# A change to a kernel

A Trainium2 kernel in raw Bass. Each change is traced through the code before it is run; then its result is given, and at the end why.

## The inputs

From the reference program:

~~~python
kernel_name = 'mk_decoder_postln_d1_seqx_r8_f8f59e'
~~~

The reference program's inputs, by name, type and shape:

~~~text
x: float32 [16, 100, 128]
ctx_1024: float32 [16, 1444, 128]
fside_Bx16_0: float32 [16, 16]
L0_attn_g_norm: float32 [128]
L0_attn_w_qkv: float32 [128, 384]
L0_attn_b_qkv: float32 [384]
L0_attn_w_proj: float32 [128, 128]
L0_attn_b_proj: float32 [128]
L0_xattn_ln1_w: float32 [128]
L0_xattn_ln1_b: float32 [128]
L0_xattn_ln2_w: float32 [128]
L0_xattn_ln2_b: float32 [128]
L0_xattn_Wq: float32 [128, 1024]
L0_xattn_Wkv: float32 [128, 2048]
L0_xattn_Wout: float32 [1024, 128]
L0_ffn_w_q: float32 [128, 2048]
L0_ffn_bn_gamma: float32 [2048]
L0_ffn_bn_beta: float32 [2048]
L0_ffn_keys: float32 [8, 32, 2, 128]
L0_ffn_down_embed: float32 [1024, 128]
L0_ffn_up_embed: float32 [1024, 128]
~~~

## The kernel

This version passes the check below. Parts that the changes do not touch are left out, as marked.

~~~python
from contextlib import ExitStack
import concourse.bass as bass
from concourse import mybir
F32 = mybir.dt.float32
F16 = mybir.dt.float16
BF16 = mybir.dt.bfloat16
U32 = mybir.dt.uint32
ALU = mybir.AluOpType
ACT = mybir.ActivationFunctionType
AX_X = mybir.AxisListType.X
P = 128
B, S, D = 16, 100, 128
NT = B * S
G = 4
NG = B // G
T = 1444
TF = T // P
TR = T - TF * P
NTILE = TF + 1
H, DH = 16, 64
HQ = H * S
PW = NTILE * P
NM = (HQ + P - 1) // P
LN3 = 1.0986122886681098
ATT_SCALE = LN3 / float(D) ** 0.5
EPS_RMS, EPS = 1e-6, 1e-5
QA_SCALE = 64.0
HEADROOM = 6.0
FH, KEYS, KD, NE = 8, 32, 128, 1024
NB = 2 * FH
def front(nc, a, m, ps):
    with ExitStack() as ctx:
        def sb(name, shape, dt=F32):
            return ctx.enter_context(nc.sbuf_tensor(name, shape, dt))
        def sem(name):
            return ctx.enter_context(nc.semaphore(name))
# ... lines 37 to 62 left out
        nb = sb("nb", [S, B])
# ... lines 64 to 112 left out
        def bank(k, parts, shape):
            names = " ".join("abc"[: len(shape)])
            n = 1
            for s in shape:
                n *= s
            v = ps[0:parts, k, 0:n]
            if len(shape) == 1:
                return v
            return v.rearrange(f"p ({names}) -> p {names}", **dict(zip("abc", shape)))
        first = Batch(None, 0)
        @block.sync
        def _(sp):
# ... lines 125 to 140 left out
            sp.dma_start(w_proj[:, :], a["L0_attn_w_proj"]).then_inc(ld_att, 16)
            sp.dma_start(bp_row[:, :], a["L0_attn_b_proj"].rearrange("d a -> a d").to_broadcast([S, D])).then_inc(ld_att, 16)
            sp.dma_start(w2_col[:, :], a["L0_xattn_ln2_w"]).then_inc(ld_att, 16)
            sp.dma_start(b2_col[:, :], a["L0_xattn_ln2_b"]).then_inc(ld_att, 16)
            ld = [(wk_t, a["wk_t"].rearrange("(h c) d -> c h d", c=DH)),
                  (wq_t, a["wq_t"].rearrange("(h c) d -> c h d", c=DH)),
                  (wv_t, a["wv_t"].rearrange("(h c) d -> c h d", c=DH)),
                  (wout, a["L0_xattn_Wout"].rearrange("(h c) n -> c h n", c=DH))]
            sp.dma_start(w1_row[:, :], a["L0_xattn_ln1_w"].rearrange("d a -> a d").to_broadcast([DH, D])).then_inc(ld_fold, 16)
            sp.dma_start(b1_row[:, :], a["L0_xattn_ln1_b"].rearrange("d a -> a d").to_broadcast([DH, D])).then_inc(ld_fold, 16)
            for dst, src in ld:
                sp.dma_start(dst[:, :, :], src).then_inc(ld_fold, 16)
            sp.dma_start(side[:, :, :].rearrange("p b h -> p (b h)"),
                         a["fside_Bx16_0"].rearrange("b h -> (b h)").rearrange("(a n) -> a n", a=1).to_broadcast([D, B * H])).then_inc(ld_side, 16)
            context_load(sp, cx, a, first.next())
        LD_ATT, LD_FOLD = 16 * 19, 16 * 6
        @block.gpsimd
        def _(pool):
# ... lines 159 to 171 left out
            pool.tensor_tensor(out=wk_t[:, :, :], in0=wk_t[:, :, :],
                               in1=w1_row[:, :].rearrange("c (a d) -> c a d", a=1).to_broadcast([DH, H, D]), op=ALU.mult).then_inc(kmul_done, 1)
            context_rstd(pool, cx, nhalf, first)
            pool.wait_ge(kmul_done, 1)
            pool.memset(wk_f[:, :, 0:1], 0.0).then_inc(kfold_done, 1)
            pool.tensor_tensor(out=wk_f[:, :, 1:D], in0=wk_t[:, :, 1:D],
                               in1=wk_t[:, :, 0:1].to_broadcast([DH, H, D - 1]), op=ALU.subtract).then_inc(kfold_done, 1)
            context_lo(pool, cx, first)
            pool.wait_ge(qa_split, 1)
            pool.tensor_tensor(out=qa_lo[:, :, :], in0=qa[:, :, :], in1=qa_hi[:, :, :], op=ALU.subtract).then_inc(qa_split, 1)
            for c in range(NG):
                cs = slice(c * G, (c + 1) * G)
# ... lines 184 to 194 left out
        def _(act):
            def probT_out(c):
                act.wait_ge(pT_ps, c + 1)
                act.activation(probT[:, c * G:(c + 1) * G, :], bank(4 + c, S, (G, S)), ACT.Copy).then_inc(pT_done, 1)
            def oT_out(c):
                act.wait_ge(o_ps, c + 1)
                act.activation(oT[:, c * G * S:(c + 1) * G * S], bank(c, D, (G * S,)), ACT.Identity,
                               bias=b_qkv[:, 2:3]).then_inc(o_done, 1)
            for c in range(NG):
                act.wait_ge(v_ps, c + 1)
                act.activation(v_sb[:, c * G:(c + 1) * G, :], bank(c, S, (G, D)), ACT.Copy).then_inc(v_done, 1)
            context_hi(act, cx, first)
            for c in range(NG):
# ... lines 208 to 217 left out
            act.wait_ge(qa_done, NG)
            act.activation(qa_hi[:, :, :], qa[:, :, :], ACT.Copy).then_inc(qa_split, 1)
            for c in range(NG):
                if c + 1 < NG:
                    probT_out(c + 1)
                oT_out(c)
            for k in range(NG):
                act.wait_ge(w2_ps, k + 1)
                act.activation(w2h[:, 4 * k:4 * k + 4, 0:D], bank(k, D, (4, D)), ACT.Copy).then_inc(w2_done, 1)
            act.wait_ge(kb_ps, 1)
            act.activation(kbar[:, :], bank(0, D, (H,)), ACT.Copy, scale=DH ** -0.5).then_inc(kbar_done, 1)
            for c in range(NG):
                act.wait_ge(rstd2_done, c + 1)
# ... lines 231 to 236 left out
            for c in range(NG):
                cs = slice(c * G * S, (c + 1) * G * S)
                act.wait_ge(ln_done, c + 1)
                act.activation(ln_hi[:, cs], lnT[:, cs], ACT.Copy).then_inc(ln_split, 1)
        @block.vector
        def _(dve):
# ... lines 243 to 253 left out
            dve.tensor_tensor(out=xr[:, :, :], in0=x_tok[:, :, :],
                              in1=rr[:, :].rearrange("s (b a) -> s b a", a=1).to_broadcast([S, B, D]), op=ALU.mult).then_inc(xr_done, 1)
            dve.wait_ge(cx.init_done, 3)
            for part in range(2):
# ... lines 258 to 280 left out
            for c in range(NG):
# ... lines 282 to 284 left out
                dve.wait_ge(mx_done, c + 1)
                dve.tensor_scalar(nb[:, cs], mx[:, cs], -ATT_SCALE, None, ALU.mult).then_inc(nb_done, 1)
            dve.wait_ge(ld_fold, LD_FOLD)
            dve.tensor_tensor(out=wv_f[:, :, :], in0=wv_t[:, :, :],
                              in1=b1_row[:, :].rearrange("c (a d) -> c a d", a=1).to_broadcast([DH, H, D]), op=ALU.mult).then_inc(vmul_done, 1)
            for c in range(NG):
                cs = slice(c * G, (c + 1) * G)
# ... lines 292 to 299 left out
            dve.tensor_tensor(out=wv_t[:, :, :], in0=wv_t[:, :, :],
                              in1=w1_row[:, :].rearrange("c (a d) -> c a d", a=1).to_broadcast([DH, H, D]), op=ALU.mult).then_inc(vmul_done, 1)
            dve.wait_ge(vmul_done, 3)
            dve.tensor_tensor(out=wv_f[:, :, 1:D], in0=wv_t[:, :, 1:D],
                              in1=wv_t[:, :, 0:1].to_broadcast([DH, H, D - 1]), op=ALU.subtract).then_inc(vfold_done, 1)
            dve.tensor_copy(wv_f[:, :, 0:1], vb[:, :].rearrange("c (h a) -> c h a", a=1)).then_inc(vfold_done, 1)
            dve.memset(w2h[:, :, D:D + 1], 0.0).then_inc(vfold_done, 1)
            dve.wait_ge(vfold_done, 3)
            dve.memset(w2h[0:1, :, D:D + 1], 1.0).then_inc(vfold_done, 1)
            def normed(c):
                dve.wait_ge(rstd_done, c + 1)
                for j in range(G):
                    b = c * G + j
                    ins = dve.tensor_scalar(x1[:, b, :], z[:, b, :], mv[:, b, 0:1], rstd[:, b:b + 1], ALU.subtract, ALU.mult)
                ins.then_inc(norm_done, 1)
            def queries_out(c):
                dve.wait_ge(ln_ps, c + 1)
                dve.tensor_scalar(lnT[:, c * G * S:(c + 1) * G * S], bank(4 + c, D, (G * S,)), w2_col[:, 0:1], b2_col[:, 0:1],
                                  ALU.mult, ALU.add).then_inc(ln_done, 1)
# ... lines 319 to 338 left out
            dve.tensor_tensor(out=kb[:, :, :], in0=side[:, :, :],
                              in1=kbar[:, :].rearrange("d (a h) -> d a h", a=1).to_broadcast([D, B, H]), op=ALU.mult).then_inc(side_done, 1)
            for c in range(NG + 1):
                if c < NG:
# ... lines 343 to 349 left out
            def prob_turned(c):
                pe.wait_ge(prob_done, c + 1)
                pe.wait_ge(qa_done, c + 1)
                for j in range(G):
                    last = pe.transpose(bank(4 + c, S, (G, S))[:, j, :], prob[:, c * G + j, :], ident[0:S, 0:S])
                last.then_inc(pT_ps, 1)
            def weighted(c):
                pe.wait_ge(pT_done, c + 1)
                for j in range(G):
                    b = c * G + j
                    last = pe.matmul(bank(c, D, (G, S))[:, j, :], v_sb[:, b, :], probT[:, b, :], start=True, stop=True)
                last.then_inc(o_ps, 1)
            def projected(c):
                pe.wait_ge(o_done, c + 1)
                for j in range(G):
                    b = c * G + j
                    last = pe.matmul(bank(4 + c, S, (G, D))[:, j, :], oT[:, b * S:(b + 1) * S], w_proj[:, :], start=True, stop=True)
                last.then_inc(y_ps, 1)
# ... lines 368 to 421 left out
    def __init__(self, i, off):
        self.i, self.off = i, off
    def val(self, coef, const):
        v = coef * self.off + const
        return v if self.i is None else self.i * (2 * coef) + v
    def next(self, n=1):
        return Batch(self.i, self.off + n)
    def is_last(self):
        return self.i is None and self.off == B - 1
    @property
    def par(self):
        return self.off % 2
    def index(self):
        return self.val(1, 0)
# ... lines 436 to 450 left out
def context_init(pool, c):
    pool.memset(c.xh[:, :, :], 1.0).then_inc(c.init_done, 1)
    for i in range(2):
        pool.memset(c.cmv[i][:, :, :], 1.0).then_inc(c.init_done, 1)
def context_load(sp, c, a, bt):
    src = a["ctx_1024"][bass.ds(bt.index(), 1), :, :].rearrange("a t d -> (a t) d")
    sp.dma_start(c.raw[bt.par][:, 0:TF, :],
                 src[0:TF * P, :].rearrange("(p j) d -> p j d", j=TF)).then_inc(c.ctx_ld[bt.par], 16)
    sp.dma_start(c.raw[bt.par][0:TR, TF, :], src[TF * P:T, :]).then_inc(c.ctx_ld[bt.par], 16)
# ... lines 460 to 482 left out
def context_rstd(pool, c, nhalf, bt):
    pool.wait_ge(c.ctx_stat, bt.val(3, 3))
    if bt.off >= 2:
        pool.wait_ge(c.xh_done, bt.val(1, -1))
    pool.tensor_tensor(out=c.crs[bt.par][:, :], in0=c.cve[:, :], in1=nhalf[:, 0:NTILE], op=ALU.pow).then_inc(c.ctx_rstd, 1)
def context_norm(dve, c, bt, part):
    if part == 0:
        dve.wait_ge(c.ctx_rstd, bt.val(1, 1))
        if bt.off >= 1:
            dve.wait_ge(c.xa_lo_done, bt.val(1, 0))
    for n in range(4 * part, 4 * part + 4):
        r = rows_of(n)
        ins = dve.tensor_scalar(c.xh[0:r, n, 1:D], c.raw[bt.par][0:r, n, 1:D], c.cmv[bt.par][0:r, n, 0:1],
                                c.crs[bt.par][0:r, n:n + 1], ALU.subtract, ALU.mult)
    if part == 2:
        ins.then_inc(c.xh_done, 1)
def context_hi(act, c, bt):
    act.wait_ge(c.xh_done, bt.val(1, 1))
    if bt.off >= 2:
        act.wait_ge(c.pv_done, NM * (bt.off - 1))
    act.activation(c.xa_hi[bt.par][:, :, :], c.xh[:, :, :], ACT.Copy).then_inc(c.xa_hi_done, 1)
def context_lo(pool, c, bt):
    pool.wait_ge(c.xa_hi_done, bt.val(1, 1))
    if bt.off >= 2:
        pool.wait_ge(c.pv_done, NM * (bt.off - 1))
    pool.tensor_tensor(out=c.xa_lo[bt.par][:, :, :], in0=c.xh[:, :, :], in1=c.xa_hi[bt.par][:, :, :],
                       op=ALU.subtract).then_inc(c.xa_lo_done, 1)
def rows_of(n):
    return P if n < TF else TR
LAG = 4
RING = 6
E_BUF, P_BUF, N_BUF = 2, 3, 4
LAST = HQ - (NM - 1) * P
GT = 4
GROUPS = -(-NM // GT)
ALL_TILES = B * NM
POOL_LO = (0, 3, 4, 7)
Q_SLOTS, FIRST_Q_SLOTS = (1, 6, 9, 10), (5, 6, 9, 10)
Y_SLOTS = (8, 12, NM, NM + 3, NM + 4, NM + 5)
Y_HEADS = tuple(tuple(range(h, min(h + 3, H))) for h in range(0, H, 3))
DRAIN = LAG + 3
STAT_SLOTS = (1, 4, 5, 7)
NORM_SLOTS = (9, 10, 11)
def tile_cols(i):
    return slice(i * P, min((i + 1) * P, HQ))
def tile_rows(i):
    return slice(0, P) if i < NM - 1 else slice(P - LAST, P)
def tile_first_query(i):
    return min(i * P, HQ - P)
def lo_of(t):
    b, i = divmod(t, NM)
    pool = b * len(POOL_LO) + sum(k <= i for k in POOL_LO)
    return pool if i in POOL_LO else t + 1 - pool
def jobs_of(t):
    if t < 0:
        return [("q", 0, 0)]
    b, i = divmod(t, NM)
    out = [("q", 0, t + 1)] if t < 3 else []
    for g, s in enumerate(Y_SLOTS):
        if i == s % NM and 0 <= b - s // NM < B:
            out.append(("Y", b - s // NM, g))
    for g, s in enumerate(Q_SLOTS if b else FIRST_Q_SLOTS):
        if i == s and b + 1 < B:
            out.append(("q", b + 1, g))
    return out
JOBS = [j for t in range(-1, ALL_TILES + DRAIN) for j in jobs_of(t)]
def job_number(job):
    return JOBS.index(job)
def taken_of(k):
    return sum(j[0] == JOBS[k][0] for j in JOBS[:k + 1])
def group_end(t):
    return t % NM % GT == GT - 1 or t % NM == NM - 1
def group_number(t):
    return t // NM * GROUPS + t % NM // GT
def cross(nc, a, m, ps):
    with ExitStack() as ctx:
        def sb(name, shape, dt=F32):
            return ctx.enter_context(nc.sbuf_tensor(name, shape, dt))
        def sem(name):
            return ctx.enter_context(nc.semaphore(name))
# ... lines 563 to 571 left out
        nmax, bias = sb("nmax", [P, N_BUF]), sb("bias", [P, N_BUF])
# ... lines 573 to 591 left out
        def score_banks(t):
            k = 3 * (t % 2)
            return ps[:, k:k + 3, :].rearrange("p a c -> p (a c)")
        def value_bank(t):
            cols, at = tile_cols(t % NM), t % NM % GT * P
            return ps[:, 6, at:at + cols.stop - cols.start]
# ... lines 598 to 600 left out
            def turn_context(b, half, made):
                sp.wait_ge(made, b + 1)
                if b >= 2:
                    sp.wait_ge(s_rdy, NM * (b - 1))
                dst, src = ((xT_hi, xa_hi), (xT_lo, xa_lo))[half]
                sp.dma_start_transpose(dst[b % 2][:, :].rearrange("d (n q) -> d n q", q=P),
                                       src[b % 2][:, :, :].rearrange("q n d -> q (n d)")).then_inc(xT_ld, 16)
            def turn_high(t):
                rows = tile_rows(t % NM)
                sp.wait_ge(hi_done, t + 1)
                if t >= RING:
                    sp.wait_ge(pv_done, t - RING + 1)
                sp.dma_start_transpose(pT[:, t % RING, 0:NTILE, 0:rows.stop - rows.start],
                                       p[t % P_BUF][rows, 0, :]).then_inc(pT_hi_ld[t % RING], 16)
            def turn_low(t):
                rows = tile_rows(t % NM)
                sp.wait_ge(lo_pool if t % NM in POOL_LO else lo_dve, lo_of(t))
                sp.dma_start_transpose(pT[:, t % RING, NTILE:2 * NTILE, 0:rows.stop - rows.start],
                                       p[t % P_BUF][rows, 1, :]).then_inc(pT_lo_ld[t % RING], 16)
# ... lines 620 to 636 left out
        def _(pool):
            def current(b):
                if b:
                    pool.wait_ge(q_taken, 4 * b)
                pool.tensor_copy(sc_cur[:, :], sc1[:, b, :])
                pool.tensor_copy(kb_cur[:, :], kb[:, b, :]).then_inc(cur_done, 1)
            def queries_lo(b, g):
                cols = slice(g * 4 * S, (g + 1) * 4 * S)
                pool.wait_ge(q_hi_done, 4 * b + g + 1)
                if b >= 2:
                    pool.wait_ge(s_rdy, NM * (b - 1))
                pool.tensor_tensor(out=q_lo[b % 2][:, cols], in0=q32[:, cols], in1=q_hi[b % 2][:, cols],
                                   op=ALU.subtract).then_inc(q_lo_done, 1)
            def low_half(t):
                rows = tile_rows(t % NM)
                pool.wait_ge(hi_done, t + 1)
                if t >= P_BUF:
                    pool.wait_ge(pT_lo_ld[(t - P_BUF) % RING], 16 * ((t - P_BUF) // RING + 1))
                pool.tensor_tensor(out=p[t % P_BUF][rows, 1, 0:T], in0=e32[t % E_BUF][rows, :], in1=p[t % P_BUF][rows, 0, 0:T],
                                   op=ALU.subtract).then_inc(lo_pool, 1)
            def y_rstd_pow(b):
                pool.wait_ge(y_norm, 4 * b + 3)
                pool.tensor_tensor(out=yrs[:, :], in0=yve[:, :], in1=nhalf[0:S, 0:1], op=ALU.pow).then_inc(y_rstd, 1)
# ... lines 660 to 683 left out
        def _(act):
            def exponent(t):
                rows = tile_rows(t % NM)
                act.wait_ge(bias_done, t + 1)
                if t >= E_BUF:
                    act.wait_ge(lo_pool if (t - E_BUF) % NM in POOL_LO else lo_dve, lo_of(t - E_BUF))
                act.activation(e32[t % E_BUF][rows, :], score_banks(t)[rows, 0:T], ACT.Exp,
                               bias=bias[rows, t % N_BUF:t % N_BUF + 1]).then_inc(e_done, 1)
            def high_half(t):
                rows = tile_rows(t % NM)
                if t >= P_BUF:
                    act.wait_ge(pT_hi_ld[(t - P_BUF) % RING], 16 * ((t - P_BUF) // RING + 1))
                act.wait_ge(e_done, t + 1)
                act.activation(p[t % P_BUF][rows, 0, 0:T], e32[t % E_BUF][rows, :], ACT.Copy).then_inc(hi_done, 1)
            def take_values(t):
                b, i = divmod(t, NM)
                act.wait_ge(pv_done, t + 1)
                if b and i < GT:
                    act.wait_ge(job_rdy, job_number(("Y", b - 1, len(Y_SLOTS) - 1)) + 1)
                cols = slice(i // GT * GT * P, tile_cols(i).stop)
                act.activation(uT[:, cols], ps[:, 6, 0:cols.stop - cols.start], ACT.Copy).then_inc(u_done, 1)
            def take_queries(b, g):
                act.wait_ge(cur_done, b + 1)
                if b:
                    act.wait_ge(q_lo_done, 4 * (b - 1) + g + 1)
                act.wait_ge(job_rdy, job_number(("q", b, g)) + 1)
                for j in range(4):
                    h = 4 * g + j
                    ins = act.activation(q32[:, h * S:(h + 1) * S], job_bank[:, j * S:(j + 1) * S], ACT.Identity,
                                         bias=kb_cur[:, h:h + 1], scale=sc_cur[:, h:h + 1])
                ins.then_inc(q_taken, 1)
            def queries_hi(b, g):
                cols = slice(g * 4 * S, (g + 1) * 4 * S)
                if b >= 2:
                    act.wait_ge(s_rdy, NM * (b - 1))
                act.wait_ge(q_taken, 4 * b + g + 1)
                act.activation(q_hi[b % 2][:, cols], q32[:, cols], ACT.Copy).then_inc(q_hi_done, 1)
            take_queries(0, 0)
            queries_hi(0, 0)
# ... lines 723 to 739 left out
        def _(dve):
            def maximum(t):
                rows, k = tile_rows(t % NM), t % N_BUF
                dve.wait_ge(s_rdy, t + 1)
                if t >= N_BUF:
                    dve.wait_ge(e_done, t - N_BUF + 1)
                dve.tensor_reduce(nmax[rows, k:k + 1], score_banks(t)[rows, 0:T], AX_X, ALU.max, negate=True).then_inc(max_done, 1)
                dve.wait_ge(max_done, t + 1)
                dve.tensor_scalar(bias[rows, k:k + 1], nmax[rows, k:k + 1], HEADROOM, None, ALU.add).then_inc(bias_done, 1)
            def low_half(t):
                rows = tile_rows(t % NM)
                dve.wait_ge(hi_done, t + 1)
                if t >= P_BUF:
                    dve.wait_ge(pT_lo_ld[(t - P_BUF) % RING], 16 * ((t - P_BUF) // RING + 1))
                dve.tensor_tensor(out=p[t % P_BUF][rows, 1, 0:T], in0=e32[t % E_BUF][rows, :], in1=p[t % P_BUF][rows, 0, 0:T],
                                  op=ALU.subtract).then_inc(lo_dve, 1)
            def take_heads(b, g):
                hs = Y_HEADS[g]
# ... lines 758 to 779 left out
            def layer_norm(b):
                dve.wait_ge(y_rstd, b + 1)
                dve.tensor_scalar(x2[:, b, :], acc[:, :], ymv[:, 0:1], yrs[:, 0:1], ALU.subtract, ALU.mult).then_inc(y_norm, 1)
            for part in range(4):
                context_stats(dve, cx, Batch(None, 1), part)
# ... lines 785 to 800 left out
        def _(pe):
            def job(kind, b, g):
# ... lines 803 to 812 left out
                else:
                    need = NM * b + min(-(-(Y_HEADS[g][-1] + 1) * S // P), NM) - 1
                    pe.wait_ge(u_done, group_number(need) + 1)
                    for j, h in enumerate(Y_HEADS[g]):
                        last = pe.matmul(job_bank[0:S, j * (D + 1):(j + 1) * (D + 1)], uT[:, h * S:(h + 1) * S], w2h[:, h, :],
# ... lines 818 to 836 left out
            def values(t):
                b, i = divmod(t, NM)
                pe.wait_ge(pT_hi_ld[t % RING], 16 * (t // RING + 1))
                if i % GT == 0 and t:
                    pe.wait_ge(u_done, group_number(t))
                out = value_bank(t)
                w = tile_cols(i).stop - tile_cols(i).start
# ... lines 844 to 860 left out
STEP_TOK = 2 * P
NSTEP = -(-NT // STEP_TOK)
PAD = P + 4
def step_shape(i):
    left = NT - i * STEP_TOK
    return (2, P) if left >= STEP_TOK else (-(-left // P), min(left, P))
def ffn(nc, a, m, ps, out):
    with ExitStack() as ctx, ExitStack() as early:
        def sb(name, shape, dt=F32, until=ctx):
            return until.enter_context(nc.sbuf_tensor(name, shape, dt))
        def sem(name):
            return ctx.enter_context(nc.semaphore(name))
        ident, nhalf, x2 = m["ident"], m["nhalf"], m["x2"]
        NC = NE // P
        K8 = 8
        HK = FH * K8
        QP = 32
# ... lines 878 to 880 left out
        ones_b = sb("ones_b", [P, P], BF16)
        off8 = sb("off8", [P, 1])
        iota_w = sb("iota_w", [P, P, P], F16)
        iota_c, iota_j = sb("iota_c", [P, 2 * NC, P], F16), sb("iota_j", [P, K8, K8], F16)
        simb = sb("simb", [P, 2, NB, KEYS])
        top, idx, idxf = sb("top", [P, 2, NB, K8]), sb("idx", [P, 2, NB, K8], U32), sb("idxf", [P, 2, NB, K8], F16)
        comb = sb("comb", [P, 2, FH, K8, K8])
        sc, pk = sb("sc", [P, 2, FH, K8]), sb("pk", [P, 2, FH, K8], U32)
        pij, pijf = sb("pij", [P, 2, 2, HK], U32), sb("pijf", [P, 2, 2, HK], F16)
        idxw, eq = sb("idxw", [P, 2 * NB, K8, K8], F16), sb("eq", [P, 2 * NB, K8, K8], F16)
        half4, half2 = sb("half4", [P, 2 * NB, 4, K8], F16), sb("half2", [P, 2 * NB, 2, K8], F16)
        ij = sb("ij", [P, 2, NB, K8], F16)
        eu, erc = sb("eu", [P, 2, HK], U32), sb("erc", [P, 2, 2, HK], U32)
        sel = sb("sel", [P, 3, 2, HK])
        dsc, esc = sb("dsc", [P, 2, FH, K8]), sb("esc", [P, 2, FH, K8])
        ssum, srec = sb("ssum", [P, 2, FH]), sb("srec", [P, 2, FH])
        rT, cT, w_hi, w_lo = sb("rT", [P, P], F16), sb("cT", [P, P], F16), sb("w_hi", [P, P], F16), sb("w_lo", [P, P], F16)
        eqc = sb("eqc", [P, 2 * NC, P], F16)
        mv_hi, mv_lo = sb("mv_hi", [P, 2 * NC, PAD], F16), sb("mv_lo", [P, 2 * NC, PAD], F16)
        gel = [sb(f"gel{i}", [P, NC, 2 * P]) for i in range(2)]
        wgt = sb("wgt", [P, NC, 2 * P])
        ost = sb("ost", [P, 2, D])
        fst, fmv, fve, frs, fnm = sb("fst", [P, 2, 6]), sb("fmv", [P, 2, 2]), sb("fve", [P, 2]), sb("frs", [P, 2]), sb("fnm", [P, 2])
        f_wq, f_wqt = sb("f_wq", [D, NB * KD], until=early), sb("f_wqt", [KD, NB, D], until=early)
        f_keys = sb("f_keys", [KD, NB, KEYS], until=early)
        f_gam, f_bet = sb("f_gam", [KD, NB], until=early), sb("f_bet", [KD, NB], until=early)
        xct = sb("xct", [S, B, D], until=early)
        msum, mean = sb("msum", [D, NG], until=early), sb("mean", [D, 1], until=early)
        cov, cw = sb("cov", [D, D], until=early), sb("cw", [KD, NB, D], until=early)
        var, vrs, gain = (sb(n, [KD, NB], until=early) for n in ("var", "vrs", "gain"))
        kscaled = sb("kscaled", [KD, NB, KEYS], until=early)
        c_rest, c_part = sb("c_rest", [1, 2, NB * KEYS], until=early), sb("c_part", [1, 2, NB * KEYS], BF16, until=early)
        iota_i, iota_f = sb("iota_i", [P, P], mybir.dt.int32, until=early), sb("iota_f", [P, P], until=early)
        early.close()
        oneh = sb("oneh", [P, P, PAD], F16)
        f_ld, f_waited = sem("f_ld"), sem("f_waited")
        fc_done, x2T_ps, x2T_done, mean_done, xcT_done = (sem(n) for n in ("fc_done", "x2T_ps", "x2T_done", "mean_done", "xcT_done"))
        xct_ps, xct_done, cov_ps, cov_done = (sem(n) for n in ("xct_ps", "xct_done", "cov_ps", "cov_done"))
        cw_ps, cw_done, var_done, vrs_done, gain_done = (sem(n) for n in ("cw_ps", "cw_done", "var_done", "vrs_done", "gain_done"))
        simc_ps, simc_hi, simc_rest, simc_done = (sem(n) for n in ("simc_ps", "simc_hi", "simc_rest", "simc_done"))
        simw_ps, simw_done, wide_done = sem("simw_ps"), sem("simw_done"), sem("wide_done")
        sim_ps, sim_done, top_done, comb_done, best_done = (sem(n) for n in ("sim_ps", "sim_done", "top_done", "comb_done", "best_done"))
        dsc_done, esc_done, pick, sel_done, selT_ps, selT_done = (sem(n) for n in ("dsc_done", "esc_done", "pick", "sel_done", "selT_ps", "selT_done"))
        wlo_done, oneh_done, g_ps, g_done, y_ps, z_done, z_rstd, fnm_done, o_done, out_done = (
            sem("f" + n) for n in ("wlo_done", "oneh_done", "g_ps", "g_done", "y_ps", "z_done", "z_rstd", "nm_done", "o_done", "out_done"))
        h_ps, gel_done = sem("h_ps"), sem("gel_done")
        wide_idx, soft_done = sem("wide_idx"), sem("soft_done")
        block = ctx.enter_context(nc.Block())
        def cols(i):
            nh, w = step_shape(i)
            return slice(i * STEP_TOK, i * STEP_TOK + nh * w)
        def groups(i):
            return step_shape(i)[1] // QP
        def group_number(i, n):
            return 4 * i + n
        def spread(v, nh):
            return v.rearrange("p (a s) -> p a s", a=nh)
        @block.sync
        def _(sp):
            for dst, src in ((f_wq[:, :], a["L0_ffn_w_q"]),
                             (f_wqt[:, 0:FH, :], a["ffn_wq_t"][0:FH * KD, :].rearrange("(n e) d -> e n d", e=KD)),
                             (f_wqt[:, FH:NB, :], a["ffn_wq_t"][FH * KD:NB * KD, :].rearrange("(n e) d -> e n d", e=KD)),
                             (f_keys[:, :, :], a["ffn_keys_t"].rearrange("e s h k -> e (s h) k")),
                             (f_gam[:, :], a["L0_ffn_bn_gamma"]),
                             (f_bet[:, :], a["L0_ffn_bn_beta"]),
                             (f_down[:, :], a["ffn_down_t"]),
                             (f_up[:, :, :], a["L0_ffn_up_embed"].rearrange("(c e) d -> e c d", e=P))):
                sp.dma_start(dst, src).then_inc(f_ld, 16)
            flat = out.rearrange("b s d -> (b s) d")
            for i in range(NSTEP):
                nh, w = step_shape(i)
                sp.wait_ge(o_done, i + 1)
                sp.dma_start(flat[cols(i), :].rearrange("(a s) d -> s a d", a=nh), ost[0:w, 0:nh, :]).then_inc(out_done, 16)
            sp.wait_ge(out_done, 16 * NSTEP)
        @block.gpsimd
        def _(pool):
            pool.iota(iota_i[:, :], pattern=[[1, P]], base=0, channel_multiplier=0).then_inc(fc_done, 1)
            pool.memset(ones_b[:, :], 1.0).then_inc(fc_done, 1)
            pool.memset(sim_c[:, :], 0.0).then_inc(fc_done, 1)
            pool.memset(off8[:, :], 0.0).then_inc(fc_done, 1)
            pool.wait_ge(fc_done, 4)
            pool.memset(off8[HK:P, :], float(NC)).then_inc(fc_done, 1)
            pool.wait_ge(fc_done, 5)
            pool.tensor_copy(iota_f[:, :], iota_i[:, :]).then_inc(fc_done, 1)
            pool.wait_ge(var_done, 3)
            pool.tensor_tensor(out=vrs[:, :], in0=var[:, :], in1=nhalf[:, 0:NB], op=ALU.pow).then_inc(vrs_done, 1)
            def combine(i):
                nh, w = step_shape(i)
                pool.wait_ge(top_done, 2 * i + 1)
                if i:
                    pool.wait_ge(best_done, 2 * i)
                for hf in range(nh):
                    ins = pool.tensor_tensor(out=comb[0:w, hf, :, :, :],
                                             in0=top[0:w, hf, 0:FH, :].rearrange("s h (i a) -> s h i a", a=1).to_broadcast([w, FH, K8, K8]),
                                             in1=top[0:w, hf, FH:NB, :].rearrange("s h (a j) -> s h a j", a=1).to_broadcast([w, FH, K8, K8]),
                                             op=ALU.add)
                ins.then_inc(comb_done, 1)
            def norm_rstd(i):
                nh, w = step_shape(i)
                pool.wait_ge(z_done, 3 * i + 3)
                pool.tensor_tensor(out=frs[0:w, 0:nh], in0=fve[0:w, 0:nh], in1=nhalf[0:w, 0:nh], op=ALU.pow).then_inc(z_rstd, 1)
            for i in range(NSTEP):
                combine(i)
                if i >= 2:
                    norm_rstd(i - 2)
            norm_rstd(NSTEP - 2)
            norm_rstd(NSTEP - 1)
        @block.scalar
        def _(act):
            for k in range(NG):
                act.wait_ge(x2T_ps, k + 1)
                act.activation(x2T[:, k * G * S:(k + 1) * G * S], ps[:, k, 0:G * S], ACT.Copy,
                               accum_out=msum[:, k:k + 1]).then_inc(x2T_done, 1)
            act.wait_ge(fc_done, 6)
            act.wait_ge(simc_ps, 1)
            act.activation(sim_c[0:1, :], ps[0:1, 6, :], ACT.Copy).then_inc(simc_hi, 1)
            for k in range(NG):
                act.wait_ge(xct_ps, k + 1)
                act.activation(xct[:, k * G:(k + 1) * G, :], ps[0:S, 4 + k % 2, :].rearrange("s (b d) -> s b d", b=G), ACT.Copy).then_inc(xct_done, 1)
            act.wait_ge(cov_ps, 1)
            act.activation(cov[:, :], ps[:, 0, 0:D], ACT.Copy, scale=1.0 / NT).then_inc(cov_done, 1)
            act.activation(iota_w[:, :, :], iota_f[:, :].rearrange("p (e a) -> p e a", a=1).to_broadcast([P, P, P]), ACT.Copy)
            act.activation(iota_c[:, :, :], iota_f[:, 0:2 * NC].rearrange("p (e a) -> p e a", a=1).to_broadcast([P, 2 * NC, P]), ACT.Copy)
            act.activation(iota_j[:, :, :], iota_f[:, 0:K8].rearrange("p (j a) -> p j a", a=1).to_broadcast([P, K8, K8]),
                           ACT.Copy).then_inc(wide_done, 1)
            act.wait_ge(simc_rest, 4)
            act.activation(sim_c[32:33, :], c_part[0:1, 0, :], ACT.Copy)
            act.activation(sim_c[64:65, :], c_part[0:1, 1, :], ACT.Copy).then_inc(simc_done, 1)
            act.wait_ge(simw_ps, 1)
            act.activation(sim_w[:, :], ps[:, 5, :], ACT.Copy).then_inc(simw_done, 1)
            def sims_out(i):
                nh, w = step_shape(i)
                act.wait_ge(sim_ps, i + 1)
                if i:
                    act.wait_ge(top_done, 2 * i)
                act.activation(simb[0:w, 0:nh, :, :].rearrange("s a n k -> s a (n k)"), ps[0:w, 0:nh, :], ACT.Copy).then_inc(sim_done, 1)
            def hidden(i, r):
                nh, w = step_shape(i)
                act.wait_ge(h_ps, 2 * i + r + 1)
                if r == 0 and i >= 2:
                    act.wait_ge(g_done, group_number(i - 1, 0))
                act.activation(gel[i % 2][:, 4 * r:4 * r + 4, 0:nh * w].rearrange("e (b c) s -> e b c s", b=2),
                               ps[:, 2:4, :].rearrange("e b (c s) -> e b c s", c=2)[:, :, :, 0:nh * w],
                               ACT.Gelu_apprx_tanh).then_inc(gel_done, 1)
            def picks(i):
                nh, w = step_shape(i)
                act.wait_ge(pick, 7 * i + 1)
                act.activation(idxw[0:w, 0:nh * NB, :, :],
                               idxf[0:w, 0:nh, :, :].rearrange("s a n (j c) -> s (a n) j c", c=1).to_broadcast([w, nh * NB, K8, K8]),
                               ACT.Copy).then_inc(wide_idx, 1)
            def last_norm(i):
                nh, w = step_shape(i)
                act.wait_ge(fnm_done, i + 1)
                if i:
                    act.wait_ge(out_done, 16 * i)
                for hf in range(nh):
                    ins = act.activation(ost[0:w, hf, :], ps[0:w, 7, hf * D:(hf + 1) * D], ACT.Identity,
                                         bias=fnm[0:w, hf:hf + 1], scale=frs[0:w, hf:hf + 1])
                ins.then_inc(o_done, 1)
            sims_out(0)
            for i in range(NSTEP):
                nh, w = step_shape(i)
                j = nh * HK
                hidden(i, 0)
                if i >= 2:
                    last_norm(i - 2)
                hidden(i, 1)
                picks(i)
                act.wait_ge(dsc_done, i + 1)
                act.activation(esc[0:w, 0:nh, :, :], dsc[0:w, 0:nh, :, :], ACT.Exp).then_inc(esc_done, 1)
                if i + 1 < NSTEP:
                    sims_out(i + 1)
                act.wait_ge(selT_ps, i + 1)
                if i:
                    act.wait_ge(oneh_done, i)
                act.activation(rT[0:j, 0:w], ps[0:j, 4, 0:w], ACT.Copy).then_inc(selT_done, 1)
                act.activation(cT[0:j, 0:w], ps[0:j, 4, P:P + w], ACT.Identity, bias=off8[0:j, 0:1]).then_inc(selT_done, 1)
                act.activation(w_hi[0:j, 0:w], ps[0:j, 4, 2 * P:2 * P + w], ACT.Copy).then_inc(selT_done, 1)
            last_norm(NSTEP - 2)
            last_norm(NSTEP - 1)
        @block.vector
        def _(dve):
            dve.wait_ge(x2T_done, NG)
            dve.tensor_reduce(mean[:, :], msum[:, :], AX_X, ALU.add).then_inc(mean_done, 1)
            dve.wait_ge(mean_done, 1)
            dve.tensor_scalar(mean[:, :], mean[:, :], 1.0 / NT, None, ALU.mult).then_inc(mean_done, 1)
            dve.wait_ge(mean_done, 2)
            for k in range(NG):
                ks = slice(k * G * S, (k + 1) * G * S)
                dve.tensor_scalar(xcT[:, ks], x2T[:, ks], mean[:, 0:1], None, ALU.subtract).then_inc(xcT_done, 1)
            dve.wait_ge(simc_hi, 1)
            dve.tensor_tensor(out=c_rest[:, 0, :], in0=ps[0:1, 6, :], in1=sim_c[0:1, :], op=ALU.subtract).then_inc(simc_rest, 1)
            dve.wait_ge(simc_rest, 1)
            dve.tensor_copy(c_part[:, 0, :], c_rest[:, 0, :]).then_inc(simc_rest, 1)
            dve.wait_ge(simc_rest, 2)
            dve.tensor_tensor(out=c_rest[:, 1, :], in0=c_rest[:, 0, :], in1=c_part[:, 0, :], op=ALU.subtract).then_inc(simc_rest, 1)
            dve.wait_ge(simc_rest, 3)
            dve.tensor_copy(c_part[:, 1, :], c_rest[:, 1, :]).then_inc(simc_rest, 1)
            for k in range(4):
                ns = slice(4 * k, 4 * k + 4)
                dve.wait_ge(cw_ps, k + 1)
                dve.tensor_tensor(out=cw[:, ns, :], in0=ps[:, 1 + k, :].rearrange("e (n d) -> e n d", n=4),
                                  in1=f_wqt[:, ns, :], op=ALU.mult).then_inc(cw_done, 1)
# ... lines 1084 to 1093 left out
            dve.tensor_tensor(out=kscaled[:, :, :], in0=f_keys[:, :, :],
                              in1=gain[:, :].rearrange("e (n a) -> e n a", a=1).to_broadcast([KD, NB, KEYS]), op=ALU.mult).then_inc(gain_done, 1)
            dve.wait_ge(wide_done, 1)
            def weigh(i, n):
                nh, w = step_shape(i)
                g = group_number(i, n)
                dve.wait_ge(g_ps, g + 1)
                if n == 0:
                    dve.wait_ge(gel_done, 2 * i + 2)
                if i and n == 0:
                    dve.wait_ge(y_ps, i)
                at = slice(n * QP, (n + 1) * QP)
                dve.tensor_tensor(out=wgt[:, :, 0:nh * w].rearrange("e c (a s) -> e a c s", a=nh)[:, :, :, at],
                                  in0=ps[:, 5 + g % 2, 0:QP * nh * NC].rearrange("e (s a c) -> e a c s", a=nh, c=NC),
                                  in1=gel[i % 2][:, :, 0:nh * w].rearrange("e c (a s) -> e a c s", a=nh)[:, :, :, at],
                                  op=ALU.mult).then_inc(g_done, 1)
# ... lines 1110 to 1124 left out
            def norm_shift(i):
                nh, w = step_shape(i)
                dve.wait_ge(z_rstd, i + 1)
                if i:
                    dve.wait_ge(o_done, i)
                dve.scalar_tensor_tensor(out=fnm[0:w, 0:nh], in0=fmv[0:w, 0:nh, 0], scalar=-1.0, in1=frs[0:w, 0:nh],
                                         op0=ALU.mult, op1=ALU.mult).then_inc(fnm_done, 1)
            def step(i):
# ... lines 1133 to 1173 left out
                dve.tensor_tensor(out=dsc[0:w, 0:nh, :, :], in0=sc[0:w, 0:nh, :, :], in1=sc[0:w, 0:nh, :, 0:1].to_broadcast([w, nh, FH, K8]),
                                  op=ALU.subtract).then_inc(dsc_done, 1)
                for hf in range(nh):
                    for h in range(FH):
# ... lines 1178 to 1190 left out
                dve.tensor_tensor(out=eq[0:w, 0:na, :, :],
                                  in0=pijf[0:w, 0:nh, :, :].rearrange("s a b (h c k) -> s (a b h) c k", h=FH, c=1).to_broadcast([w, na, K8, K8]),
                                  in1=iota_j[0:w, :, :].rearrange("s (a j) k -> s a j k", a=1).to_broadcast([w, na, K8, K8]),
                                  op=ALU.is_equal).then_inc(pick, 1)
                dve.wait_ge(soft_done, 3 * i + 1)
                dve.reciprocal(srec[0:w, 0:nh, :], ssum[0:w, 0:nh, :]).then_inc(soft_done, 1)
# ... lines 1197 to 1201 left out
                    dve.wait_ge(selT_ps, i)
                dve.tensor_tensor(out=sel[0:w, 2, 0:nh, :].rearrange("s a (h k) -> s (a h) k", h=FH),
                                  in0=esc[0:w, 0:nh, :, :].rearrange("s a h k -> s (a h) k"),
                                  in1=srec[0:w, 0:nh, :].rearrange("s a (h c) -> s (a h) c", c=1).to_broadcast([w, nh * FH, K8]),
                                  op=ALU.mult).then_inc(soft_done, 1)
                dve.wait_ge(pick, 7 * i + 5)
                dve.tensor_tensor(out=half4[0:w, 0:na, :, :], in0=eq[0:w, 0:na, 0:4, :], in1=eq[0:w, 0:na, 4:8, :], op=ALU.add).then_inc(pick, 1)
                dve.wait_ge(pick, 7 * i + 6)
                dve.tensor_tensor(out=half2[0:w, 0:na, :, :], in0=half4[0:w, 0:na, 0:2, :], in1=half4[0:w, 0:na, 2:4, :], op=ALU.add).then_inc(pick, 1)
                dve.wait_ge(pick, 7 * i + 7)
                dve.tensor_tensor(out=ij[0:w, 0:nh, :, :].rearrange("s a n k -> s (a n) k"), in0=half2[0:w, 0:na, 0, :], in1=half2[0:w, 0:na, 1, :],
                                  op=ALU.add).then_inc(sel_done, 1)
                dve.wait_ge(sel_done, 4 * i + 1)
                dve.scalar_tensor_tensor(out=eu[0:w, 0:nh, :], in0=ij[0:w, 0:nh, 0:FH, :].rearrange("s a h k -> s a (h k)"), scalar=float(KEYS),
                                         in1=ij[0:w, 0:nh, FH:NB, :].rearrange("s a h k -> s a (h k)"), op0=ALU.mult, op1=ALU.add).then_inc(sel_done, 1)
                dve.wait_ge(sel_done, 4 * i + 2)
                dve.tensor_scalar(erc[0:w, 0, 0:nh, :], eu[0:w, 0:nh, :], P - 1, None, ALU.bitwise_and)
                dve.tensor_scalar(erc[0:w, 1, 0:nh, :], eu[0:w, 0:nh, :], 7, None, ALU.logical_shift_right).then_inc(sel_done, 1)
                dve.wait_ge(sel_done, 4 * i + 3)
                dve.tensor_copy(sel[0:w, 0:2, 0:nh, :], erc[0:w, :, 0:nh, :]).then_inc(sel_done, 1)
                if i:
                    weigh(i - 1, 3)
                dve.wait_ge(selT_done, 3 * i + 1)
                if i:
                    dve.wait_ge(g_ps, group_number(i, 0))
                dve.tensor_tensor(out=oneh[0:j, :, 0:w], in0=iota_w[0:j, :, 0:w],
                                  in1=rT[0:j, 0:w].rearrange("p (a s) -> p a s", a=1).to_broadcast([j, P, w]), op=ALU.is_equal)
                dve.wait_ge(selT_done, 3 * i + 3)
                dve.tensor_tensor(out=eqc[0:j, 0:nb, 0:w], in0=iota_c[0:j, 0:nb, 0:w],
                                  in1=cT[0:j, 0:w].rearrange("p (a s) -> p a s", a=1).to_broadcast([j, nb, w]), op=ALU.is_equal).then_inc(wlo_done, 1)
                dve.tensor_tensor(out=w_lo[0:j, 0:w], in0=ps[0:j, 4, 2 * P:2 * P + w], in1=w_hi[0:j, 0:w], op=ALU.subtract).then_inc(wlo_done, 1)
                dve.wait_ge(wlo_done, 2 * i + 1)
                for wx, dst in ((w_hi, mv_hi), (w_lo, mv_lo)):
                    if wx is w_lo:
                        dve.wait_ge(wlo_done, 2 * i + 2)
                    ins = dve.tensor_tensor(out=dst[0:j, 0:nb, 0:w], in0=eqc[0:j, 0:nb, 0:w],
                                            in1=wx[0:j, 0:w].rearrange("p (a s) -> p a s", a=1).to_broadcast([j, nb, w]), op=ALU.mult)
                ins.then_inc(oneh_done, 1)
            for i in range(NSTEP):
                step(i)
            for part in range(3):
                norm_stats(NSTEP - 2, part)
            norm_shift(NSTEP - 2)
            for n in range(groups(NSTEP - 1)):
                weigh(NSTEP - 1, n)
            for part in range(3):
                norm_stats(NSTEP - 1, part)
            norm_shift(NSTEP - 1)
        @block.tensor
        def _(pe):
            for k in range(NG):
                for j in range(G):
                    last = pe.transpose(ps[:, k, j * S:(j + 1) * S], x2[:, k * G + j, :], ident[0:S, 0:S])
                last.then_inc(x2T_ps, 1)
            pe.wait_ge(f_ld, 16 * 8)
            for n in range(NB):
                last = pe.matmul(ps[0:1, 6, n * KEYS:(n + 1) * KEYS], f_bet[:, n:n + 1], f_keys[:, n, :], start=True, stop=True)
            last.then_inc(simc_ps, 1)
            for k in range(NG):
                pe.wait_ge(xcT_done, k + 1)
                if k >= 2:
                    pe.wait_ge(xct_done, k - 1)
# ... lines 1264 to 1281 left out
            pe.wait_ge(simc_done, 1)
            pe.wait_ge(simw_done, 1)
            def sims(i):
                nh, w = step_shape(i)
                if i:
                    pe.wait_ge(sim_done, i)
                for hf in range(nh):
                    at = slice(i * STEP_TOK + hf * w, i * STEP_TOK + (hf + 1) * w)
                    pe.matmul(ps[0:w, hf, :], ones_b[:, 0:w], sim_c[:, :], start=True, stop=False)
                    last = pe.matmul(ps[0:w, hf, :], xcT[:, at], sim_w[:, :], start=False, stop=True)
                last.then_inc(sim_ps, 1)
            def hidden(i, r):
                nh, w = step_shape(i)
                if i or r:
                    pe.wait_ge(gel_done, 2 * i + r)
                for c in range(4):
                    last = pe.matmul(ps[:, 2 + c // 2, (c % 2) * STEP_TOK:(c % 2) * STEP_TOK + nh * w],
                                     f_down[:, (4 * r + c) * P:(4 * r + c + 1) * P], x2T[:, cols(i)], start=True, stop=True)
                last.then_inc(h_ps, 1)
            def expert_rows(i, n):
                nh, w = step_shape(i)
                j, nb, g = nh * HK, nh * NC, group_number(i, n)
                if n == 0:
                    pe.wait_ge(oneh_done, i + 1)
                if g >= 2:
                    pe.wait_ge(g_done, g - 1)
                for q in range(QP):
                    s = n * QP + q
                    dst = ps[:, 5 + g % 2, q * nb:(q + 1) * nb]
                    pe.matmul(dst, oneh[0:j, :, s], mv_hi[0:j, 0:nb, s], start=True, stop=False)
                    last = pe.matmul(dst, oneh[0:j, :, s], mv_lo[0:j, 0:nb, s], start=False, stop=True)
                last.then_inc(g_ps, 1)
            def turned(i):
                nh, w = step_shape(i)
                j = nh * HK
                pe.wait_ge(soft_done, 3 * i + 3)
                pe.wait_ge(sel_done, 4 * i + 4)
                if i:
                    pe.wait_ge(wlo_done, 2 * i)
                for n in range(3):
                    last = pe.transpose(ps[0:j, 4, n * P:n * P + w], sel[0:w, n, 0:nh, :].rearrange("s a k -> s (a k)"), ident[0:w, 0:w])
                last.then_inc(selT_ps, 1)
            def add_experts(i):
                nh, w = step_shape(i)
                pe.wait_ge(g_done, group_number(i, groups(i)))
                if i:
                    pe.wait_ge(o_done, i)
                for hf in range(nh):
                    at = i * STEP_TOK + hf * w
                    pe.matmul(ps[0:w, 7, hf * D:(hf + 1) * D], x2T[:, at:at + w], ident[:, :], start=True, stop=False)
                    for c in range(NC):
                        last = pe.matmul(ps[0:w, 7, hf * D:(hf + 1) * D], wgt[:, c, hf * w:(hf + 1) * w], f_up[:, c, :], start=False, stop=c == NC - 1)
                last.then_inc(y_ps, 1)
            sims(0)
            for i in range(NSTEP):
                hidden(i, 0)
                if i:
                    expert_rows(i - 1, 0)
                    expert_rows(i - 1, 1)
                hidden(i, 1)
                if i:
                    expert_rows(i - 1, 2)
                    expert_rows(i - 1, 3)
# ... lines 1345 to 1352 left out
def decoder(nc, a, out):
    with ExitStack() as whole, ExitStack() as part:
        def sb(name, shape, dt=F32, until=whole):
            return until.enter_context(nc.sbuf_tensor(name, shape, dt))
        ps = whole.enter_context(nc.psum_tensor("ps", [P, 8, 512], F32))
# ... lines 1358 to 1368 left out
        m["context"] = Context(lambda name, shape, dt=F32: sb(name, shape, dt, part), lambda name: whole.enter_context(nc.semaphore(name)))
# ... lines 1370 to 1373 left out
def kernel(**inputs):
# ... lines 1375 to 1396 left out
    for n, v in arrays.items():
        v = np.ascontiguousarray(v)
        feed[f"in_{n}"] = v
        aps[n] = nc.dram_tensor(f"in_{n}", v.shape, mybir.dt.from_np(v.dtype), kind="ExternalInput").ap()
    out = nc.dram_tensor("out_x", (B, S, D), F32, kind="ExternalOutput").ap()
# ... lines 1402 to 1405 left out
~~~

## The check

Each version is built for the chip and then run in the instruction-level simulator with its race detector on. The run must end, and the outputs must be finite and agree with the reference within bounds. A version can fail by a data race, a semaphore race, a deadlock, NaN or inf, wrong values, a read of memory that it has not written, or a refusal by the build. The simulator fills memory that was never written with NaN and refuses most reads of bytes that still belong to an earlier tile.

## Change 1, to the kernel above

~~~diff
--- before.py
+++ after.py
@@ -925,6 +925,7 @@
             sem("f" + n) for n in ("wlo_done", "oneh_done", "g_ps", "g_done", "y_ps", "z_done", "z_rstd", "nm_done", "o_done", "out_done"))
         h_ps, gel_done = sem("h_ps"), sem("gel_done")
         wide_idx, soft_done = sem("wide_idx"), sem("soft_done")
+        eqc_done, mv_done = sem("feqc_done"), sem("fmv_done")
         block = ctx.enter_context(nc.Block())
         def cols(i):
             nh, w = step_shape(i)
@@ -979,10 +980,23 @@
                 nh, w = step_shape(i)
                 pool.wait_ge(z_done, 3 * i + 3)
                 pool.tensor_tensor(out=frs[0:w, 0:nh], in0=fve[0:w, 0:nh], in1=nhalf[0:w, 0:nh], op=ALU.pow).then_inc(z_rstd, 1)
+            def weighted_blocks(i):
+                nh, w = step_shape(i)
+                j, nb = nh * HK, nh * NC
+                pool.wait_ge(eqc_done, i + 1)
+                pool.wait_ge(selT_done, 3 * i + 2)
+                if i:
+                    pool.wait_ge(g_ps, group_number(i, 0))
+                pool.tensor_tensor(out=mv_hi[0:j, 0:nb, 0:w], in0=eqc[0:j, 0:nb, 0:w],
+                                   in1=w_hi[0:j, 0:w].rearrange("p (a s) -> p a s", a=1).to_broadcast([j, nb, w]), op=ALU.mult)
+                pool.wait_ge(wlo_done, i + 1)
+                pool.tensor_tensor(out=mv_lo[0:j, 0:nb, 0:w], in0=eqc[0:j, 0:nb, 0:w],
+                                   in1=w_lo[0:j, 0:w].rearrange("p (a s) -> p a s", a=1).to_broadcast([j, nb, w]), op=ALU.mult).then_inc(mv_done, 1)
             for i in range(NSTEP):
                 combine(i)
                 if i >= 2:
                     norm_rstd(i - 2)
+                weighted_blocks(i)
             norm_rstd(NSTEP - 2)
             norm_rstd(NSTEP - 1)
         @block.scalar
@@ -1053,9 +1067,10 @@
                 act.wait_ge(selT_ps, i + 1)
                 if i:
                     act.wait_ge(oneh_done, i)
-                act.activation(rT[0:j, 0:w], ps[0:j, 4, 0:w], ACT.Copy).then_inc(selT_done, 1)
+                    act.wait_ge(mv_done, i)
                 act.activation(cT[0:j, 0:w], ps[0:j, 4, P:P + w], ACT.Identity, bias=off8[0:j, 0:1]).then_inc(selT_done, 1)
                 act.activation(w_hi[0:j, 0:w], ps[0:j, 4, 2 * P:2 * P + w], ACT.Copy).then_inc(selT_done, 1)
+                act.activation(rT[0:j, 0:w], ps[0:j, 4, 0:w], ACT.Copy).then_inc(selT_done, 1)
             last_norm(NSTEP - 2)
             last_norm(NSTEP - 1)
         @block.vector
@@ -1223,20 +1238,16 @@
                     weigh(i - 1, 3)
                 dve.wait_ge(selT_done, 3 * i + 1)
                 if i:
+                    dve.wait_ge(mv_done, i)
+                dve.tensor_tensor(out=eqc[0:j, 0:nb, 0:w], in0=iota_c[0:j, 0:nb, 0:w],
+                                  in1=cT[0:j, 0:w].rearrange("p (a s) -> p a s", a=1).to_broadcast([j, nb, w]), op=ALU.is_equal).then_inc(eqc_done, 1)
+                dve.wait_ge(selT_done, 3 * i + 2)
+                dve.tensor_tensor(out=w_lo[0:j, 0:w], in0=ps[0:j, 4, 2 * P:2 * P + w], in1=w_hi[0:j, 0:w], op=ALU.subtract).then_inc(wlo_done, 1)
+                dve.wait_ge(selT_done, 3 * i + 3)
+                if i:
                     dve.wait_ge(g_ps, group_number(i, 0))
                 dve.tensor_tensor(out=oneh[0:j, :, 0:w], in0=iota_w[0:j, :, 0:w],
-                                  in1=rT[0:j, 0:w].rearrange("p (a s) -> p a s", a=1).to_broadcast([j, P, w]), op=ALU.is_equal)
-                dve.wait_ge(selT_done, 3 * i + 3)
-                dve.tensor_tensor(out=eqc[0:j, 0:nb, 0:w], in0=iota_c[0:j, 0:nb, 0:w],
-                                  in1=cT[0:j, 0:w].rearrange("p (a s) -> p a s", a=1).to_broadcast([j, nb, w]), op=ALU.is_equal).then_inc(wlo_done, 1)
-                dve.tensor_tensor(out=w_lo[0:j, 0:w], in0=ps[0:j, 4, 2 * P:2 * P + w], in1=w_hi[0:j, 0:w], op=ALU.subtract).then_inc(wlo_done, 1)
-                dve.wait_ge(wlo_done, 2 * i + 1)
-                for wx, dst in ((w_hi, mv_hi), (w_lo, mv_lo)):
-                    if wx is w_lo:
-                        dve.wait_ge(wlo_done, 2 * i + 2)
-                    ins = dve.tensor_tensor(out=dst[0:j, 0:nb, 0:w], in0=eqc[0:j, 0:nb, 0:w],
-                                            in1=wx[0:j, 0:w].rearrange("p (a s) -> p a s", a=1).to_broadcast([j, nb, w]), op=ALU.mult)
-                ins.then_inc(oneh_done, 1)
+                                  in1=rT[0:j, 0:w].rearrange("p (a s) -> p a s", a=1).to_broadcast([j, P, w]), op=ALU.is_equal).then_inc(oneh_done, 1)
             for i in range(NSTEP):
                 step(i)
             for part in range(3):
@@ -1303,6 +1314,7 @@
                 j, nb, g = nh * HK, nh * NC, group_number(i, n)
                 if n == 0:
                     pe.wait_ge(oneh_done, i + 1)
+                    pe.wait_ge(mv_done, i + 1)
                 if g >= 2:
                     pe.wait_ge(g_done, g - 1)
                 for q in range(QP):
@@ -1317,7 +1329,7 @@
                 pe.wait_ge(soft_done, 3 * i + 3)
                 pe.wait_ge(sel_done, 4 * i + 4)
                 if i:
-                    pe.wait_ge(wlo_done, 2 * i)
+                    pe.wait_ge(wlo_done, i)
                 for n in range(3):
                     last = pe.transpose(ps[0:j, 4, n * P:n * P + w], sel[0:w, n, 0:nh, :].rearrange("s a k -> s (a k)"), ident[0:w, 0:w])
                 last.then_inc(selT_ps, 1)
~~~

### Trace

1. The diff, hunk by hunk:
   - Two semaphores are added, `feqc_done` and `fmv_done`.
   - Pool gains `weighted_blocks(i)`, which writes `mv_hi` and `mv_lo` from `eqc`, `w_hi` and `w_lo`. It is called after `combine(i)` and `norm_rstd(i - 2)`.
   - ScalarE gains a wait on `mv_done`, and its order over bank 4 becomes `cT`, `w_hi`, `rT`.
   - VectorE now does `eqc`, then `w_lo` (reads bank 4), then `oneh`. `oneh_done` moves to `oneh`, and `wlo_done` counts one per step instead of two.
   - PE `expert_rows` adds a wait on `mv_done`, and `turned` waits `wlo_done` at `i` instead of `2 * i`.

2. Shapes. `NT` = 1600 and `STEP_TOK` = 256, so `NSTEP` = 7. Steps 0 to 5 have nh=2, w=128, j=128, nb=16. Step 6 has 64 tokens left, so nh=1, w=64, j=64, nb=8 and two groups. Group numbers are 4i+n, and `g_ps` reaches 24 before step 6's groups. Every new slice fits its buffer (`eqc` is [128,16,128], `mv_hi` is [128,16,132]).

3. New Pool operands. `eqc`, `w_hi`, `w_lo`, `mv_hi` and `mv_lo` are all fp16 in SBUF, so Pool touches no PSUM. The stride-0 broadcast has the form already used in `combine`. The names `feqc_done` and `fmv_done` repeat none of the printed semaphore names. SBUF growth is zero.

4. Are the inputs of `weighted_blocks(0)` written first? `eqc_done` reaches 1 after the `eqc` compare. `selT_done >= 2` follows `cT` and `w_hi`, since one engine makes these increments in order. `wlo_done >= 1` follows `w_lo`. At i=3 the values are `eqc_done` 4, `selT_done` 11, `g_ps` 12 and `wlo_done` 4. At i=6 they are 7, 20, 24 and 7. Reads after writes are covered for each tensor.

5. Can `mv_hi` or `mv_lo` be overwritten while PE reads it? At i=3, `pool.wait_ge(g_ps, group_number(i, 0))` asks for 12, the end of `expert_rows(2, 3)`, the last reader of step 2. In the other direction, `pe.wait_ge(mv_done, i + 1)` stands before the first matmul of the step. `mv_done` is on the second Pool product only. Each Q7 core takes its instructions in FIFO order and keeps its own partitions, and completion requires all cores, so the first product is finished as well.

6. Can the inputs be overwritten while Pool reads them? `eqc` and `w_lo` in step i come after `dve.wait_ge(mv_done, i)`, which covers both Pool products of step i-1. `w_hi` is rewritten after `act.wait_ge(mv_done, i)`. VectorE's own reads of `cT`, `w_hi` and `rT` in step i-1 precede `oneh_done` = i on a strict FIFO engine, and ScalarE waits for that. SBUF is covered.

7. `oneh` is the tensor allocated after `early.close()`, so it may lie over early buffers. Its first write now stands later in VectorE's stream than before and follows `wide_done` and `selT_done >= 3`. No earlier access is introduced there. PE waits `oneh_done >= i + 1`, and VectorE still waits `g_ps >= 4i` before rewriting `oneh`.

8. Deadlock? Pool order is combine(0), blocks(0), combine(1), blocks(1), combine(2), norm_rstd(0), blocks(2) and so on.
   - Blocks(0) needs `eqc` and `w_lo` of step 0, for which VectorE needs ScalarE's selection copies; these follow `turned(0)`. Nothing in that chain needs combine(1).
   - In step 3, blocks(3) needs `g_ps` 12. `weigh(2, 3)` has already waited for the same 12 on VectorE, and PE reaches it with `mv_done` 3, given by blocks(2).
   - ScalarE at i=3 needs `mv_done` 3, which Pool gives before combine(3).
   - At the end, blocks(6) precedes `norm_rstd(5)`. VectorE issues `step(6)`, including `eqc` and `w_lo`, before the tail's `norm_stats(5)` and `norm_shift(5)`.
   
   The printed lines close no cycle. Part of `step` and PE's last lines are left out, so their exact placement is not judged.

9. Bank 4 against the next transpose. `turned(i)` waits `wlo_done >= i`, and `w_lo` of step i-1 requires only `selT_done >= 3(i-1)+2`. Could PE overwrite bank 4 while ScalarE still copies `rT`? `turned(i)` also waits `sel_done >= 4i+4`. That increment is in VectorE's step i, issued after step i-1's `dve.wait_ge(selT_done, 3 * i + 3)`. With i=3 this means `selT_done` 9, so `rT` of step 2 is finished. This pair is ordered.

10. Bank 4 inside one step. The old VectorE code waited `selT_done >= 3i+3` before `w_lo`, and all three ScalarE reads of bank 4 lay before that value. The new code has `dve.wait_ge(selT_done, 3 * i + 2)` before `w_lo` with `in0=ps[0:j, 4, 2 * P:2 * P + w]`. The third ScalarE instruction is now `rT[0:j, 0:w]` from `ps[0:j, 4, 0:w]`. For step 0, `w_lo` may start at `selT_done` = 2, which is when `rT` may also be reading. The columns differ (0:128 against 256:384), but bank 4 and partitions 0:128 are shared.

11. Does anything else order these two reads? VectorE's wait for 3i+3 comes after `w_lo`. ScalarE's `rT` waits on nothing VectorE signals after `w_lo`: its waits are `selT_ps >= i+1`, `oneh_done >= i` and `mv_done >= i`. Neither direction has an edge. The Trainium skill, on PSUM bank collisions, says two engines on one bank and quadrant at once raise an error even when both only read and even on disjoint columns. It asks for semaphore guards by bank.

12. Would the reads meet in time? `eqc` at w=128 covers 16*128 = 2048 elements, about 1.1 to 1.2 us in the two-element fp16 mode. ScalarE needs about 0.3 us for each 128-element copy, so `rT` usually ends about 0.6 us after `cT`. Usual timing therefore keeps them apart, and a check of actual overlap would see nothing. A check based on ordering would report the pair. The values themselves would be right, since both accesses are reads.

13. Other values. `w_lo` still subtracts `w_hi` from the full PSUM weight, and the two products match the old loop. `off8` is still the bias of `cT`. The semaphores count monotonically with one incrementing engine each within `wlo_done`, `eqc_done`, `mv_done` and `selT_done`, so no wait can be met by another engine's increment.

14. Weighing. SBUF hazards, counts and progress close on the printed lines. The one open access is VectorE's `w_lo` read of bank 4 against ScalarE's `rT` read, unordered from step 0. The printed bank accesses examined here are otherwise separated by semaphores. The forecast is a PSUM bank conflict reported as a race. The main doubt is whether two time-separated reads are reported.

Verdict before the run: it fails with a data race (chance of passing: 42 in 100).

### Result

The version failed with a data race.

~~~text
PsumBankConflict: PSUM bank conflict (core 0): DVE READ(ps) and the earlier Activation READ(ps) both use PSUM bank 4, partitions 0-31, and nothing orders them: the earlier instruction is Activation instruction #899 and engine DVE is only synchronized with Activation instructions through #898.
Prior Instruction I-19093 : ACT Activation out=[dt.float16@rT_set:[[128, 128], [1, 128]]] in=[dt.float32@ps_set+2048:[[4096, 128], [1, 128]], 0, 1, 0] func=ActivationFunctionType.Copy  update:S[selT_done]++1
Current Instruction I-19407 : DVE TensorTensor wait:S[selT_done]>=2 out=[dt.float16@w_lo_set:[[128, 128], [1, 128]]] in=[dt.float32@ps_set+2304:[[4096, 128], [1, 128]], dt.float16@w_hi_set:[[128, 128], [1, 128]]] op=AluOpType.subtract  update:S[fwlo_done]++1
~~~

## Trying a fix

Step 10 found this fault, and step 11 the missing edge. Activation #899 is the `rT` copy, `selT_done` increment 3; `w_lo` waits only for `selT_done>=2`, hence synchronization through #898, the `w_hi` copy. Bank 4 needs the count `3 * i + 3` before `w_lo`.

~~~diff
--- before.py
+++ after.py
@@ -1242,7 +1242,6 @@
                 dve.tensor_tensor(out=eqc[0:j, 0:nb, 0:w], in0=iota_c[0:j, 0:nb, 0:w],
                                   in1=cT[0:j, 0:w].rearrange("p (a s) -> p a s", a=1).to_broadcast([j, nb, w]), op=ALU.is_equal).then_inc(eqc_done, 1)
-                dve.wait_ge(selT_done, 3 * i + 2)
+                dve.wait_ge(selT_done, 3 * i + 3)
                 dve.tensor_tensor(out=w_lo[0:j, 0:w], in0=ps[0:j, 4, 2 * P:2 * P + w], in1=w_hi[0:j, 0:w], op=ALU.subtract).then_inc(wlo_done, 1)
-                dve.wait_ge(selT_done, 3 * i + 3)
                 if i:
                     dve.wait_ge(g_ps, group_number(i, 0))
~~~

All three ScalarE reads of bank 4 now finish before VectorE's `w_lo` read, and `wlo_done` then implies that they are finished before the next `turned`. The wait moves up by one instruction and serves `oneh` too. The `rT` copy waits on nothing that `w_lo` or `oneh` of the same step supplies, so no cycle forms. Pool may still begin `mv_hi` at `3 * i + 2`, since it reads no PSUM. The remaining risk is a second fault around Pool's products or the left-out lines. Chance of passing: 90 in 100.

The patched version passed the check.

The pass confirms that `3 * i + 3` before `w_lo` orders the reported pair, and that no second fault showed in the simulator; the patched version was not run on a chip. The patch cures the fault and gives up only the overlap of `w_lo` with the `rT` copy. A wait on `wlo_done` before the `rT` copy would order the pair the other way; no run tested that.

## Why change 1 failed

The rule comes from the message and from the Trainium skill on PSUM bank collisions: two engines in one bank and quadrant at the same time is an error, reads against reads included, with mostly wrong data for the readers. Before the change, `dve.wait_ge(selT_done, 3 * i + 3)` protected these lines. On a chip the `eqc` compare makes overlap unlikely by timing alone, but does not order it.

The trace in hindsight. The forecast before the run was right, and steps 10 and 11 decided it. One sentence is false as a statement about a chip: step 12 says that the values would be right because both accesses are reads. The Trainium skill on PSUM bank collisions says that colliding readers mostly get wrong data. The sentence did not carry the verdict, which rested on the missing order. Step 14's open doubt, whether two time-separated reads are reported, is settled by the message "nothing orders them". The pass of the patched version agrees with the closing of the SBUF, count and deadlock checks in steps 4 to 9 and 13 in the simulator; for a chip it settles nothing. Step 8 leaned partly on left-out lines of `step` and of PE's tail, and said so.

To carry over. When a change reorders one engine's accesses to a PSUM bank or lowers another engine's wait to an earlier count, check that every access of the first engine to the same bank and 32-partition quadrant is still ordered before or after the other engine's access, not just the one that produces the needed operand; disjoint columns and read-only access do not help.
